# A change to a kernel

A Trainium2 kernel in raw Bass. Each change is traced through the code before it is run; then its result is given, and at the end why.

## The inputs

The reference program's inputs, by name, type and shape:

~~~text
x: float32 [1250, 512]
src: int32 [41250]
dst: int32 [41250]
edge_weight: float32 [41250]
L0_gnn_W1: float32 [512, 512]
L0_gnn_b1: float32 [512]
L0_gnn_W2: float32 [512, 512]
L0_gnn_b2: float32 [512]
L0_ffn_ln_scale: float32 [512]
L0_ffn_ln_bias: float32 [512]
L0_ffn_shared_in_w: float32 [2048, 512]
L0_ffn_shared_out_w: float32 [512, 1024]
L0_ffn_shared_out_b: float32 [512]
L0_ffn_expert_in_w: float32 [2048, 512]
L0_ffn_expert_out_weight: float32 [8, 512, 1024]
L0_ffn_expert_out_bias: float32 [8, 512]
L0_ffn_group_gate_w: float32 [2, 512]
L0_ffn_expert_gate_w: float32 [8, 512]
L0_ffn_group_bias: float32 [2]
L0_ffn_expert_bias: float32 [8]
~~~

## The kernel

This version passes the check below. Parts that the changes do not touch are left out, as marked.

~~~python
import concourse.bass as bass
from concourse import mybir
from contextlib import ExitStack
NODES, DIM, EDGES = 1250, 512, 41250
PT = 125
NT = NODES // PT
CT = DIM // 128
CH = 128
NCH = 324
CG = NCH // 3
DW = 16
NWIN = -(-NODES // DW)
DPAD = NWIN * DW
SLO = NODES // 2
HW2 = 313
SLP = 2 * HW2
KEYS = 2 * DW
NQ = 4
AHEAD = 2
NB = 4
HID = 1024
NE = 8
WS = 64.0
HS = 16.0
LNEPS = 1e-5
def gnn_ffn_kernel(nc, io, out, debug=None):
    f32, i32, i16 = mybir.dt.float32, mybir.dt.int32, mybir.dt.int16
    bf16, f16 = mybir.dt.bfloat16, mybir.dt.float16
    ALU = mybir.AluOpType
    ACT = mybir.ActivationFunctionType
    AX = mybir.AxisListType
    ds = bass.ds
    ctx = ExitStack()
    with ctx:
        size_of = {f32: 4, i32: 4, i16: 2, bf16: 2, f16: 2}
        base = 16512
        class Region:
            def __init__(self, start, size):
                self.at, self.end, self.start = start, start + size, start
            def __call__(self, name, shape, dt):
                n = size_of[dt]
                for s in shape[1:]:
                    n *= s
                t = nc.alloc_sbuf_tensor_at(name, shape, dt, offset=self.at)
                self.at += -(-n // 32) * 32
                assert self.at <= self.end, (name, self.at - self.start, self.end - self.start)
                return t
        def region(size):
            nonlocal base
            r = Region(base, size)
            base += size
            return r
        keep = region(20480 + 8704+256)
        slots = region(NE * 16384)
        share = region(40960)
        stage = region(212832 - base + 16512)
        def pb(name, banks=1, dt=f32):
            n = 512 * banks if dt == f32 else 1024 * banks
            return ctx.enter_context(nc.psum_tensor(name, [128, n], dt))
        def sem(name):
            return ctx.enter_context(nc.semaphore(name))
        x_sb = keep("x_sb", [PT, NT, DIM], f32)
        identf = keep("identf", [128, 128], f32)
        ident = keep("ident", [128, 128], f16)
        onesf = keep("onesf", [CG, NWIN], f32)
        AT_h = nc.alloc_sbuf_tensor_at("AT_h", [PT, NT, 2, DPAD], f16, offset=slots.start)
        AT_l = nc.alloc_sbuf_tensor_at("AT_l", [PT, NT, 2, DPAD], f16, offset=slots.start + NT * 2 * DPAD * 2)
        slots.at += NT * 2 * DPAD * 2 * 2
        e_src = share("e_src", [CH, NCH], i32)
        e_dst = share("e_dst", [CH, NCH], i32)
        e_w = share("e_w", [CH, NCH], f32)
        dst_c = share("dst_c", [CG, 3, CH], i32)
        slo_f = share("slo_f", [CH, NCH], f32)
        key_f = share("key_f", [CH, NCH], f32)
        wq = share("wq", [CH, NCH, NQ], bf16)
        scr0 = share("scr0", [CH, NCH], f32)
        scr1 = share("scr1", [CH, NCH], f32)
        oh_src = share("oh_src", [CH, NB * SLP], bf16)
        oh_key = share("oh_key", [CH, NB * 128], bf16)
        iota_s = share("iota_s", [CH, SLP], i16)
        iota_k = share("iota_k", [CH, NWIN * KEYS], i16)
        R = [share(f"R{i}", [128, SLP], f32) for i in range(2)]
        T = [slots(f"T{i}", [PT, 5 * 2 * KEYS], f32) for i in range(2)]
        comb = slots("comb", [128, 2 * KEYS], f32)
        tri = slots("tri", [128, 128], f32)
        dmm = slots("dmm", [CG, 6], f32)
        diag = slots("diag", [CG, 6, CG], f32)
        c_up = share("c_up", [NWIN, NCH], f32)
        c_dn = share("c_dn", [NWIN, NCH], f32)
        hit = slots("hit", [NWIN, NCH], f32)
        hit2 = slots("hit2", [NWIN, NCH], f32)
        wlim = slots("wlim", [NWIN, 2], f32)
        rcol = slots("rcol", [NWIN, 4], f32)
        pmark = keep("pmark", [1, 1], f32)
        amark = keep("amark", [1, 2], f32)
        scr_mark = keep("scr_mark", [1, 4], f32)
        rng = keep("rng", [1, NWIN * 4], i32)
        g_share = Region(share.start, 40960)
        xs = g_share("xs", [PT, NT, 2, DIM], f16)
        aggT = g_share("aggT", [128, CT, 2, NODES], f16)
        W = [slots(f"W{i}", [128, CT, 2, DIM], f16) for i in range(2)]
        xt = [slots(f"xt{i}", [PT, DIM], f32) for i in range(2)]
        raw = [stage(f"raw{i}", [128, 1024], f32) for i in range(2)]
        f_share = Region(share.start, 40960)
        zf = f_share("zf", [PT, NT, DIM], f32)
# ... lines 106 to 108 left out
        f_slots = Region(slots.start, NE * 16384)
# ... lines 110 to 136 left out
        e4 = [keep(f"e4_{i}", [PT, NT, 4], f32) for i in range(4)]
        r1 = [keep(f"r1_{i}", [PT, NT], f32) for i in range(5)]
        i4 = keep("i4", [PT, 4], f32)
        psR = [pb(f"psR{i}", 2) for i in range(2)]
        psT = [pb(f"psT{i}") for i in range(2)]
        psX = [pb(f"psX{i}") for i in range(2)]
        s_edge = [sem(f"s_edge{i}") for i in range(4)]
        s_const = sem("s_const")
        s_pc = sem("s_pc")
        s_vc = sem("s_vc")
# ... lines 147 to 151 left out
        oh_ready = sem("oh_ready")
        oh_free = sem("oh_free")
        r_full = sem("r_full")
        r_copied = sem("r_copied")
        t_full = sem("t_full")
        t_copied = sem("t_copied")
        at_hi = sem("at_hi")
        at_ready = sem("at_ready")
        s_dbg = sem("s_dbg")
        s_x = sem("s_x")
        s_bias = sem("s_bias")
        s_small = sem("s_small")
# ... lines 164 to 200 left out
        SPANS = [(0, 500), (500, 500), (1000, 250)]
        P_W, P_IN, P_OUT, P_EXP = 0, 4, 20, 24
        block = ctx.enter_context(nc.Block())
        @block.sync
        def _(sp):
            sp.dma_start(e_dst[:, :], io["e_dst"]).then_inc(s_edge[0], 16)
            sp.dma_start(dst_c[:, :, :], io["dst_c"]).then_inc(s_edge[1], 16)
            sp.dma_start(e_src[:, :], io["e_src"]).then_inc(s_edge[2], 16)
            sp.dma_start(e_w[:, :], io["e_w"]).then_inc(s_edge[3], 16)
            sp.dma_start(x_sb[:, :, :], io["x"]).then_inc(s_x, 16)
            for dst_t, name in ((b_bc[0], "b1"), (b_bc[1], "b2"), (gb10, "gb10")):
                sp.dma_start(dst_t[:, :], io[name].partition_broadcast(PT)).then_inc(s_small, 16)
            sp.dma_start(lnw[:, :, :], io["lnw"]).then_inc(s_small, 16)
            sp.dma_start(gate_raw[:, :, :], io["gate"]).then_inc(s_small, 16)
            def piece(i, p, src):
                if not isinstance(p, int) or p >= 2:
                    sp.wait_ge(w_lo, p - 1)
                sp.dma_start(raw[i][:, :], src).then_inc(s_w[i], 16)
            for p in range(P_EXP):
                name, q = ("gw", p) if p < P_IN else ("inw", p - P_IN) if p < P_OUT else ("outw", p - P_OUT)
                piece(p % 2, p, io[name][q])
            sp.wait_ge(w_lo, P_OUT + 1)
            sp.dma_start(bias9[:, :], io["bias9"]).then_inc(s_bias, 16)
            with sp.Fori(0, NE) as e:
                for q in range(4):
                    piece(q % 2, e * 4 + (P_EXP + q), io["expw"][ds(e, 1), q].rearrange("o p n -> (o p) n"))
            sp.wait_ge(s_final, NT)
            sp.dma_start(out.rearrange("(t p) n -> p t n", p=PT), x_sb[:, :, :]).then_inc(s_out, 16)
            sp.wait_ge(s_out, 16)
            if debug is not None:
                sp.wait_ge(at_ready, AHEAD + NWIN)
                sp.dma_start(debug["AT"][0], AT_h[:, :, :, :]).then_inc(s_dbg, 16)
                sp.dma_start(debug["AT"][1], AT_l[:, :, :, :]).then_inc(s_dbg, 16)
                sp.wait_ge(s_dbg, 32)
                sp.wait_ge(s_rng, 1)
                sp.dma_start(debug["rng"].rearrange("a (w k) -> a w k", k=4)[:, :, 0:3], rng[:, :].rearrange("a (w k) -> a w k", k=4)[:, :, 0:3]).then_inc(s_dbg, 16)
                sp.wait_ge(s_dbg, 48)
        @block.gpsimd
        def _(pool):
            g = nc.gpsimd
            g.memset(identf[:, :], 0.0).then_inc(s_pc, 1)
            g.memset(comb[:, :], 0.0).then_inc(s_pc, 1)
            g.memset(tri[:, :], 1.0).then_inc(s_pc, 1)
            g.memset(onesf[:, :], 1.0).then_inc(s_const, 1)
            pool.wait_ge(s_pc, 1)
            g.affine_select(out=identf[:, :], in_=identf[:, :], compare_op=ALU.not_equal, fill=1.0, base=0,
                            pattern=[[-1, 128]], channel_multiplier=1).then_inc(s_const, 1)
            pool.wait_ge(s_pc, 3)
            g.affine_select(out=tri[:, :], in_=tri[:, :], compare_op=ALU.is_gt, fill=0.0, base=0,
                            pattern=[[1, 128]], channel_multiplier=-1).then_inc(s_const, 1)
            g.iota(c_up[:, :], [[1, NCH]], base=1, channel_multiplier=0,
                   allow_small_or_imprecise_dtypes=True).then_inc(s_const, 1)
            g.iota(c_dn[:, :], [[-1, NCH]], base=NCH, channel_multiplier=0,
                   allow_small_or_imprecise_dtypes=True).then_inc(s_const, 1)
            g.iota(wlim[:, :], [[DW - 1, 2]], base=0, channel_multiplier=DW,
                   allow_small_or_imprecise_dtypes=True).then_inc(s_const, 1)
            g.iota(iota_s[:, :], [[1, SLP]], base=0, channel_multiplier=0,
                   allow_small_or_imprecise_dtypes=True).then_inc(s_const, 1)
            g.iota(iota_k[:, :], [[1, NWIN * KEYS]], base=0, channel_multiplier=0,
                   allow_small_or_imprecise_dtypes=True).then_inc(s_const, 1)
            g.iota(i4[:, :], [[-1, 4]], base=4, channel_multiplier=0,
                   allow_small_or_imprecise_dtypes=True).then_inc(s_const, 1)
            pool.wait_ge(s_pc, 2)
            cv = comb[:, :].rearrange("p (s m d) -> p m s d", s=2, m=2)
            n = 3
            for q in range(NQ):
                for s in range(2):
                    v = cv[:, 1 if q == NQ - 1 else 0, s, :]
                    last = g.affine_select(out=v, in_=v, compare_op=ALU.not_equal, fill=1.0,
                                           base=-(q * KEYS + s * DW), pattern=[[-1, DW]], channel_multiplier=1)
                    n += 1
                    last.then_inc(s_pc, 1)
                    pool.wait_ge(s_pc, n)
            g.tensor_copy(ident[:, :], identf[:, :]).then_inc(s_const, 1)
            def split(i, w):
                pool.wait_ge(t_copied, AHEAD + w + 1)
                src = T[i][:, :].rearrange("p (j m d) -> p j m d", m=2, d=DW)
                hi = AT_h[:, :, :, ds(w * DW, DW)]
                lo = AT_l[:, :, :, ds(w * DW, DW)]
                g.tensor_copy(hi, src).then_inc(at_hi, 1)
                pool.wait_ge(at_hi, w + 1)
                g.tensor_tensor(lo, src, hi, ALU.subtract).then_inc(at_ready, 1)
            g.memset(pmark[:, :], 0.0).then_inc(at_ready, AHEAD)
            split(0, 0)
            with pool.Fori(0, (NWIN - 1) // 2) as i:
                split(1, 2 * i + 1)
                split(0, 2 * i + 2)
        @block.vector
        def _(dve):
            v = nc.vector
            steps = [0]
            def link(ins):
                ins.then_inc(s_vc, 1)
                steps[0] += 1
                dve.wait_ge(s_vc, steps[0])
            def split_lo(i, p, dst):
                dve.wait_ge(w_hi, p + 1)
                v.scalar_tensor_tensor(dst[1], raw[i][:, :].rearrange("p (a n) -> p a n", a=dst[1].shape[1]), WS,
                                       dst[0], ALU.mult, ALU.subtract).then_inc(w_lo, 1)
            def rsqrt(vin, n, calls=[0]):
                vin.then_inc(s_sqin, 1)
                calls[0] += 1
                dve.wait_ge(s_sqin, calls[0])
                dve.wait_ge(s_sqout, calls[0])
                link(v.reciprocal(rx[:, 0:n], rw[:, 0:n]))
                link(v.tensor_tensor(rw[:, 0:n], rx[:, 0:n], rx[:, 0:n], ALU.mult))
                link(v.tensor_tensor(rw[:, 0:n], rw[:, 0:n], rv[:, 0:n], ALU.mult))
                link(v.tensor_scalar(rw[:, 0:n], rw[:, 0:n], -0.5, 1.5, ALU.mult, ALU.add))
                link(v.tensor_tensor(rx[:, 0:n], rx[:, 0:n], rw[:, 0:n], ALU.mult))
            def row_stats(src):
                for t in range(NT):
                    last = v.bn_stats(st6[:, t, :], src[:, t, :])
                link(last)
                for t in range(NT):
                    last = v.bn_aggr(mv[:, t, :], st6[:, t, :])
                link(last)
                rsqrt(v.tensor_scalar(rv[:, 0:NT], mv[:, :, 1], LNEPS, None, ALU.add), NT)
            dve.wait_ge(s_edge[1], 16)
            v.tensor_reduce(dmm[:, 0:3], dst_c[:, :, :], AX.X, ALU.min).then_inc(s_vc, 1)
            link(v.tensor_reduce(dmm[:, 3:6], dst_c[:, :, :], AX.X, ALU.max))
            steps[0] += 1
            dve.wait_ge(s_vc, steps[0])
            dve.wait_ge(s_const, 2)
            for k in range(6):
                v.tensor_scalar(diag[:, k, :], identf[0:CG, 0:CG], dmm[:, k:k + 1], None, ALU.mult).then_inc(s_dmm, 1)
            dve.wait_ge(s_edge[2], 16)
            dve.wait_ge(s_edge[0], 16)
            dlow, srcf, shi = scr0, scr1, slo_f
            v.tensor_single_scalar(dlow[:, :].bitcast(i32), e_dst[:, :], DW - 1, op=ALU.bitwise_and).then_inc(s_vc, 1)
            steps[0] += 1
            link(v.tensor_copy(srcf[:, :], e_src[:, :]))
# ... lines 332 to 335 left out
            dve.wait_ge(s_bc, 2)
            dve.wait_ge(s_const, 6)
            link(v.tensor_scalar(hit[:, :], psX[1][0:NWIN, 0:NCH], wlim[:, 0:1], None, ALU.is_ge))
            link(v.scalar_tensor_tensor(hit[:, :], psX[0][0:NWIN, 0:NCH], wlim[:, 1:2], hit[:, :], ALU.is_le, ALU.mult))
            v.tensor_tensor(hit2[:, :], hit[:, :], c_dn[:, :], ALU.mult).then_inc(s_vc, 1)
            steps[0] += 1
            link(v.tensor_tensor(hit[:, :], hit[:, :], c_up[:, :], ALU.mult))
            v.tensor_reduce(rcol[:, 0:1], hit2[:, :], AX.X, ALU.max).then_inc(s_vc, 1)
            steps[0] += 1
            link(v.tensor_reduce(rcol[:, 1:2], hit[:, :], AX.X, ALU.max))
            link(v.tensor_scalar(rcol[:, 2:3], rcol[:, 0:1], -1.0, float(NCH), ALU.mult, ALU.add))
            link(v.tensor_scalar(rcol[:, 2:3], rcol[:, 2:3], float(NCH - 3), None, ALU.min))
            link(v.tensor_tensor(rcol[:, 3:4], rcol[:, 1:2], rcol[:, 2:3], ALU.subtract))
            v.tensor_scalar(rcol[:, 3:4], rcol[:, 3:4], 3.0, None, ALU.max).then_inc(s_rcol, 1)
            dve.wait_ge(s_edge[3], 16)
            link(v.memset(wq[:, :, NQ - 1], 1.0))
            link(v.tensor_copy(wq[:, :, 0], e_w[:, :]))
            link(v.tensor_tensor(scr0[:, :], e_w[:, :], wq[:, :, 0], ALU.subtract))
            link(v.tensor_copy(wq[:, :, 1], scr0[:, :]))
            link(v.tensor_tensor(scr0[:, :], scr0[:, :], wq[:, :, 1], ALU.subtract))
            link(v.tensor_copy(wq[:, :, 2], scr0[:, :]))
            dve.wait_ge(s_rrow, 1)
            v.tensor_copy(rng[0:1, :].rearrange("p (w k) -> p k w", k=4)[:, 0:3, :],
                          psX[0][0:1, 0:3 * NWIN].rearrange("p (k w) -> p k w", k=3)).then_inc(s_rng, 1)
            dve.wait_ge(s_rng, 1)
            for p in range(P_IN):
# ... lines 362 to 366 left out
                                        ALU.subtract))
            link(v.memset(ones16[:, :], 1.0))
            dve.wait_ge(s_const, 10)
            v.memset(scr1[:, 0:1], 0.0).then_inc(oh_free, NB)
            with dve.Fori(0, NWIN) as w:
                c0 = dve.value_load(rng[0:1, ds(4 * w, 1)], min_val=0, max_val=NCH - 3)
                cnt = dve.value_load(rng[0:1, ds(4 * w + 1, 1)], min_val=3, max_val=NCH)
                n0 = dve.value_load(rng[0:1, ds(4 * w + 2, 1)], min_val=0, max_val=NCH * NWIN)
                with dve.Fori(0, cnt) as k:
                    c = dve.snap(c0 + k).with_bounds(min_val=0, max_val=NCH - 1)
                    slot = dve.snap((n0 + k) % NB, min_val=0, max_val=NB - 1)
                    dve.wait_ge(oh_free, n0 + k + 1)
                    v.tensor_scalar(oh_src[:, ds(slot * SLP, SLP)], iota_s[:, :], slo_f[:, ds(c, 1)], None,
                                    ALU.is_equal)
                    v.scalar_tensor_tensor(
                        oh_key[:, ds(slot * 128, 128)].rearrange("p (q k) -> p q k", q=NQ),
                        iota_k[:, ds(w * KEYS, KEYS)].unsqueeze(1).to_broadcast([CH, NQ, KEYS]),
                        key_f[:, ds(c, 1)],
                        wq[:, ds(c, 1), :].rearrange("p o q -> p (o q)").unsqueeze(2).to_broadcast([CH, NQ, KEYS]),
                        ALU.is_equal, ALU.mult).then_inc(oh_ready, 1)
            dve.wait_ge(s_x, 16)
            row_stats(x_sb)
            link(v.tensor_copy(rs[:, :], rx[:, 0:NT]))
# ... lines 390 to 398 left out
            def rows_lo(i, t, n):
                dve.wait_ge(xs_hi, n + 1)
                v.tensor_tensor(xs[:, ds(t, 1), 1, :].rearrange("p o n -> p (o n)"), xt[i][:, :],
                                xs[:, ds(t, 1), 0, :].rearrange("p o n -> p (o n)"), ALU.subtract).then_inc(xs_lo, 1)
            for t in range(NT):
                if t >= 2:
# ... lines 405 to 434 left out
            def in_piece(p):
                k, q = divmod(p - P_IN, 8)
                c, half = divmod(q, 2)
                wh = inW[1 - k][:, c:c + 1, :, half * 1024:half * 1024 + 1024]
                return wh[:, :, 0, :], wh[:, :, 1, :]
# ... lines 440 to 457 left out
            def flat_lo(t):
                dve.wait_ge(fl_hi, t + 1)
                v.tensor_tensor(flatT[:, :, 1, t * PT:(t + 1) * PT], vt[t % 2][:, :].rearrange("p (c n) -> p c n", c=CT),
                                flatT[:, :, 0, t * PT:(t + 1) * PT], ALU.subtract).then_inc(fl_lo, 1)
# ... lines 462 to 478 left out
            def wide(a):
                return a[:, :].unsqueeze(2).to_broadcast([PT, NT, 4])
# ... lines 481 to 495 left out
            def top(best, onehot):
                link(v.tensor_reduce(best[:, :], pr[:, :, :], AX.X, ALU.max))
                link(v.tensor_tensor(cand[:, :, :], pr[:, :, :], wide(best), ALU.is_equal))
                link(v.tensor_tensor(cand[:, :, :], cand[:, :, :], i4b, ALU.mult))
                link(v.tensor_reduce(den[:, :], cand[:, :, :], AX.X, ALU.max))
                link(v.tensor_tensor(onehot, cand[:, :, :], wide(den), ALU.is_equal))
# ... lines 502 to 539 left out
            def out_piece(slot, q):
                wh = outW[slot][:, 2 * q:2 * q + 2, :, :]
                return wh[:, :, 0, :], wh[:, :, 1, :]
# ... lines 543 to 554 left out
            def expert_tile(i, e, t, n):
                dve.wait_ge(out_full, 2 * NT + n + 1)
                dve.wait_ge(out_read, 2 * NT + n)
                xv = x_sb[:, ds(t, 1), :].rearrange("p o n -> p (o n)")
                return v.scalar_tensor_tensor(xv, psX[i][0:PT, :], comb8[:, ds(t, 1), ds(e, 1)].rearrange("p o n -> p (o n)"),
                                              xv, ALU.mult, ALU.add)
# ... lines 561 to 575 left out
        def _(pe):
            t = nc.tensor
            pe.wait_ge(s_dmm, 6)
            pe.wait_ge(s_const, 2)
            for k in range(6):
                last = t.matmul(psX[k // 3][0:NWIN, (k % 3) * CG:(k % 3 + 1) * CG], onesf[0:CG, 0:NWIN],
                                diag[:, k, :], start=True, stop=True)
                if k % 3 == 2:
                    last.then_inc(s_bc, 1)
            pe.wait_ge(s_rcol, 1)
            pe.wait_ge(s_const, 3)
            t.matmul(psX[0][0:1, 0:NWIN], rcol[:, 2:3], identf[0:NWIN, 0:NWIN], start=True, stop=True)
            t.matmul(psX[0][0:1, NWIN:2 * NWIN], rcol[:, 3:4], identf[0:NWIN, 0:NWIN], start=True, stop=True)
            t.matmul(psX[0][0:1, 2 * NWIN:3 * NWIN], rcol[:, 3:4], tri[0:NWIN, 0:NWIN], start=True,
                     stop=True).then_inc(s_rrow, 1)
            pe.wait_ge(s_rng, 1)
            pe.wait_ge(s_const, 10)
            def window(i, w):
                pe.wait_ge(r_copied, w + 1)
                cnt = pe.value_load(rng[0:1, ds(4 * w + 1, 1)], min_val=3, max_val=NCH)
                n0 = pe.value_load(rng[0:1, ds(4 * w + 2, 1)], min_val=0, max_val=NCH * NWIN)
                def step(k, start, stop):
                    slot = pe.snap((n0 + k) % NB, min_val=0, max_val=NB - 1)
                    pe.wait_ge(oh_ready, n0 + k + 1)
                    for h in range(2):
                        last = t.matmul(psR[i][:, h * 512:h * 512 + HW2], oh_key[:, ds(slot * 128, 128)],
                                        oh_src[:, ds(slot * SLP + h * HW2, HW2)], start=start, stop=stop)
                    last.then_inc(oh_free, 1)
                    return last
                step(0, True, False)
                with pe.Fori(1, cnt - 1) as k:
                    step(k, False, False)
                step(cnt - 1, False, True)
                t.matmul(psX[1][:, 0:1], ident[:, :], ident[:, 0:1], start=True, stop=True).then_inc(r_full, 1)
            def combine(i, w):
                pe.wait_ge(r_copied, AHEAD + w + 1)
                pe.wait_ge(t_copied, w + 1)
                for j in range(5):
                    last = t.matmul(psT[i][0:PT, j * 64:j * 64 + 64], R[i][:, j * PT:(j + 1) * PT], comb[:, :],
                                    start=True, stop=True)
                last.then_inc(t_full, 1)
            t.matmul(psX[1][:, 0:1], ident[:, :], ident[:, 0:1], start=True, stop=True).then_inc(t_full, AHEAD)
            window(0, 0)
            with pe.Fori(0, (NWIN - 1) // 2) as i:
                window(1, 2 * i + 1)
                combine(0, 2 * i)
                window(0, 2 * i + 2)
                combine(1, 2 * i + 1)
            combine(0, NWIN - 1)
            pe.wait_ge(at_ready, AHEAD + NWIN)
            with pe.Fori(0, NT) as j:
                for m in range(2):
                    for k in range(2 * NT):
                        A = (AT_h, AT_l)[k % 2]
                        last = t.matmul(psX[0][0:PT, ds(j + m * NT, 1)], A[:, k // 2, m, ds(j * PT, PT)],
                                        ones16[:, :], start=(k == 0), stop=(k == 2 * NT - 1))
            t.matmul(psX[1][:, 0:1], ident[:, :], ident[:, 0:1], start=True, stop=True).then_inc(s_deg, 1)
            def aggregate(layer):
                pe.wait_ge(xs_lo, (layer + 1) * NT)
# ... lines 635 to 745 left out
        def _(act):
            a = nc.scalar
            def split_hi(i, p, dst):
                act.wait_ge(s_w[i], (p // 2 + 1) * 16)
                a.activation(dst, raw[i][:, :].rearrange("p (a n) -> p a n", a=dst.shape[1]), ACT.Copy,
                             scale=WS).then_inc(w_hi, 1)
            for p in range(P_IN):
                split_hi(p % 2, p, W[p // 2][:, 2 * (p % 2):2 * (p % 2) + 2, 0, :])
            def evac_r(i, w):
                act.wait_ge(r_full, w + 1)
                act.wait_ge(t_full, w + 1)
                a.activation(R[i][:, :].rearrange("p (h s) -> p h s", h=2),
                             psR[i][:, :].rearrange("p (h s) -> p h s", h=2)[:, :, 0:HW2],
                             ACT.Copy).then_inc(r_copied, 1)
            def evac_t(i, w):
                act.wait_ge(t_full, AHEAD + w + 1)
                act.wait_ge(at_ready, w + 1)
                a.activation(T[i][:, :], psT[i][0:PT, 0:320], ACT.Copy).then_inc(t_copied, 1)
            act.wait_ge(s_const, 10)
            a.activation(amark[:, 0:1], ident[0:1, 0:1], ACT.Copy).then_inc(t_copied, AHEAD)
            a.activation(amark[:, 1:2], ident[0:1, 0:1], ACT.Copy).then_inc(r_copied, AHEAD)
            evac_r(0, 0)
            with act.Fori(0, (NWIN - 1) // 2) as i:
                evac_r(1, 2 * i + 1)
                evac_t(0, 2 * i)
                evac_r(0, 2 * i + 2)
                evac_t(1, 2 * i + 1)
            evac_t(0, NWIN - 1)
            def sqrt(n, calls):
                act.wait_ge(s_sqin, calls)
                a.activation(rw[:, 0:n], rv[:, 0:n], ACT.Sqrt).then_inc(s_sqout, 1)
            def rows_hi(layer):
                for t in range(NT):
                    act.wait_ge(xt_ready, layer * NT + t + 1)
                    a.activation(xs[:, t, 0, :], xt[t % 2][:, :], ACT.Copy).then_inc(xs_hi, 1)
            def agg_high(layer):
                for c in range(CT):
                    ps = agg_ps[c % 2]
                    act.wait_ge(agg_full, layer * CT + c + 1)
                    a.activation(aggT[:, c, 0, 0:1000].rearrange("p (a n) -> p a n", a=2),
                                 ps[0][:, :].rearrange("p (a n) -> p a n", a=2)[:, :, 0:500], ACT.Copy)
                    a.activation(aggT[:, c, 0, 1000:NODES], ps[1][:, 0:250], ACT.Copy).then_inc(agg_hi, 1)
            sqrt(NT, 1)
            sqrt(2 * NT, 2)
# ... lines 790 to 825 left out
            with act.Fori(0, NE // 2 - 1) as ep:
                for u in range(2):
                    act.wait_ge(out_full, ep * (2 * NT) + (2 * NT + (u + 1) * NT))
                    for q in range(4):
                        act.wait_ge(s_w[q % 2], ep * 64 + ((P_EXP + 8 + 4 * u + q) // 2 + 1) * 16)
                        a.activation(outW[1 + u][:, 2 * q:2 * q + 2, 0, :], raw[q % 2][:, :].rearrange("p (a n) -> p a n", a=2),
                                     ACT.Copy, scale=WS).then_inc(w_hi, 1)
_OUT_ROWS = NODES
DEBUG = False
def kernel(**inputs):
# ... lines 836 to 840 left out
    arrays, io = {}, {}
    def give(name, a):
        a = np.ascontiguousarray(a)
        arrays[f"in_{name}"] = a
        io[name] = nc.dram_tensor(f"in_{name}", a.shape, _mybir.dt.from_np(a.dtype), kind="ExternalInput").ap()
    def padded(a, fill):
        return np.concatenate([a, np.full(NCH * CH - EDGES, fill, a.dtype)])
    src, dst = padded(inputs["src"], 4000), padded(inputs["dst"], 2 * NODES)
    give("e_src", src.reshape(NCH, CH).T)
    give("e_dst", dst.reshape(NCH, CH).T)
    give("e_w", padded(inputs["edge_weight"], 0).reshape(NCH, CH).T)
    give("dst_c", dst.reshape(3, CG, CH).transpose(1, 0, 2))
    give("x", inputs["x"].reshape(NT, PT, DIM).transpose(1, 0, 2))
    give("b1", inputs["L0_gnn_b1"])
    give("b2", inputs["L0_gnn_b2"])
# ... lines 856 to 867 left out
    out = nc.dram_tensor("out_0_dram", (_OUT_ROWS, DIM), _mybir.dt.float32, kind="ExternalOutput").ap()
    dbg = None
    if DEBUG:
        at = nc.dram_tensor("dbg_AT", (2, PT, NT, 2, DPAD), _mybir.dt.float16, kind="ExternalOutput").ap()
        rg = nc.dram_tensor("dbg_rng", (1, NWIN * 4), _mybir.dt.int32, kind="ExternalOutput").ap()
# ... lines 873 to 877 left out
~~~

## The check

Each version is built for the chip and then run in the instruction-level simulator with its race detector on. The run must end, and the outputs must be finite and agree with the reference within bounds. A version can fail by a data race, a semaphore race, a deadlock, NaN or inf, wrong values, a read of memory that it has not written, or a refusal by the build. The simulator fills memory that was never written with NaN and refuses most reads of bytes that still belong to an earlier tile. The race detector takes semaphore waits and drains, with what follows from them, as order. Queue order serves between TensorE's matmuls and transposes, except in the row-tile case below; on another engine it does not order a compute instruction's write after an earlier compute instruction's read, whatever the distance. It also counts as data races, when nothing orders them, two engines on one PSUM bank and 32-partition quadrant, reads included; two matmuls from different row tiles of one tiling mode into one bank and quadrant; and two Pool instructions in which different Q7 cores both read or both write the same 16 partitions, the cores being counted from each operand's start partition. A wait on an engine's compute instruction covers its earlier compute instructions. Most reads of SBUF or PSUM bytes last written under another tensor's name are refused, padding included.

## Change 1, to the kernel above

~~~diff
--- before.py
+++ after.py
@@ -8,15 +8,20 @@
 CH = 128
 NCH = 324
 CG = NCH // 3
+GC = 3
+NG = NCH // GC
+NCP = NCH + GC
 DW = 16
 NWIN = -(-NODES // DW)
-DPAD = NWIN * DW
+DPAD = 1272
 SLO = NODES // 2
 HW2 = 313
 SLP = 2 * HW2
 KEYS = 2 * DW
 NQ = 4
 AHEAD = 2
+NOH = 9
+NKR = 3
 NB = 4
 HID = 1024
 NE = 8
@@ -50,7 +55,7 @@
             r = Region(base, size)
             base += size
             return r
-        keep = region(20480 + 8704+256)
+        keep = region(20480 + 8704 + 896)
         slots = region(NE * 16384)
         share = region(40960)
         stage = region(212832 - base + 16512)
@@ -66,40 +71,56 @@
         AT_h = nc.alloc_sbuf_tensor_at("AT_h", [PT, NT, 2, DPAD], f16, offset=slots.start)
         AT_l = nc.alloc_sbuf_tensor_at("AT_l", [PT, NT, 2, DPAD], f16, offset=slots.start + NT * 2 * DPAD * 2)
         slots.at += NT * 2 * DPAD * 2 * 2
-        e_src = share("e_src", [CH, NCH], i32)
-        e_dst = share("e_dst", [CH, NCH], i32)
-        e_w = share("e_w", [CH, NCH], f32)
-        dst_c = share("dst_c", [CG, 3, CH], i32)
-        slo_f = share("slo_f", [CH, NCH], f32)
-        key_f = share("key_f", [CH, NCH], f32)
-        wq = share("wq", [CH, NCH, NQ], bf16)
-        scr0 = share("scr0", [CH, NCH], f32)
-        scr1 = share("scr1", [CH, NCH], f32)
-        oh_src = share("oh_src", [CH, NB * SLP], bf16)
-        oh_key = share("oh_key", [CH, NB * 128], bf16)
+        prep = Region(share.at, 13000)
+        e_src = prep("e_src", [CH, NCP], i32)
+        e_dst = prep("e_dst", [CH, NCP], i32)
+        e_w = prep("e_w", [CH, NCP], f32)
+        scr0 = prep("scr0", [CH, NCP], f32)
+        scr1 = prep("scr1", [CH, NCP], f32)
+        c_up = prep("c_up", [NWIN, NCH], f32)
+        c_dn = prep("c_dn", [NWIN, NCH], f32)
+        oh_src = share("oh_src", [CH, NOH * SLP], bf16)
+        share.at = max(share.at, prep.at)
+        oh_key = share("oh_key", [CH, NKR * 4 * 128], bf16)
+        eq = share("eq", [CH, NKR, 4, KEYS], bf16)
+        key_g = share("key_g", [CH, NG, 4], f32)
+        slo_f = share("slo_f", [CH, NCP], f32)
+        key_f = share("key_f", [CH, NCP], f32)
+        wq = share("wq", [CH, NCP, NQ], bf16)
         iota_s = share("iota_s", [CH, SLP], i16)
         iota_k = share("iota_k", [CH, NWIN * KEYS], i16)
         R = [share(f"R{i}", [128, SLP], f32) for i in range(2)]
+        prep3 = Region(slots.at, 2560)
+        step_d = prep3("step_d", [CG, 3, CH], f32)
+        ends_f = prep3("ends_f", [1, 2, NG], f32)
         T = [slots(f"T{i}", [PT, 5 * 2 * KEYS], f32) for i in range(2)]
         comb = slots("comb", [128, 2 * KEYS], f32)
         tri = slots("tri", [128, 128], f32)
         dmm = slots("dmm", [CG, 6], f32)
+        dst_c = slots("dst_c", [CG, 3, CH + 1], i32)
+        viol = slots("viol", [CG, 2], f32)
+        vrow = slots("vrow", [1, 4], f32)
+        ones1 = slots("ones1", [1, 128], f32)
         diag = slots("diag", [CG, 6, CG], f32)
-        c_up = share("c_up", [NWIN, NCH], f32)
-        c_dn = share("c_dn", [NWIN, NCH], f32)
-        hit = slots("hit", [NWIN, NCH], f32)
-        hit2 = slots("hit2", [NWIN, NCH], f32)
+        prep2 = Region(slots.at, 4096)
+        hit = prep2("hit", [NWIN, NCH], f32)
+        hit2 = prep2("hit2", [NWIN, NCH], f32)
+        ends_i = prep2("ends_i", [1, 2, NG], i32)
+        base_f = prep2("base_f", [1, NG + 1], f32)
+        xt = [slots(f"xt{i}", [PT, DIM], f32) for i in range(2)]
         wlim = slots("wlim", [NWIN, 2], f32)
         rcol = slots("rcol", [NWIN, 4], f32)
+        marks = keep("marks", [1, 8], f32)
         pmark = keep("pmark", [1, 1], f32)
         amark = keep("amark", [1, 2], f32)
+        base_i = keep("base_i", [1, NG + 4], i32)
+        flag_i = keep("flag_i", [1, 1], i32)
         scr_mark = keep("scr_mark", [1, 4], f32)
         rng = keep("rng", [1, NWIN * 4], i32)
         g_share = Region(share.start, 40960)
         xs = g_share("xs", [PT, NT, 2, DIM], f16)
         aggT = g_share("aggT", [128, CT, 2, NODES], f16)
         W = [slots(f"W{i}", [128, CT, 2, DIM], f16) for i in range(2)]
-        xt = [slots(f"xt{i}", [PT, DIM], f32) for i in range(2)]
         raw = [stage(f"raw{i}", [128, 1024], f32) for i in range(2)]
         f_share = Region(share.start, 40960)
         zf = f_share("zf", [PT, NT, DIM], f32)
@@ -137,10 +158,11 @@
         e4 = [keep(f"e4_{i}", [PT, NT, 4], f32) for i in range(4)]
         r1 = [keep(f"r1_{i}", [PT, NT], f32) for i in range(5)]
         i4 = keep("i4", [PT, 4], f32)
+        print("SPACE", keep.end - keep.at, slots.end - slots.at, f_slots.end - f_slots.at, share.end-share.at, stage.end - stage.at)
         psR = [pb(f"psR{i}", 2) for i in range(2)]
         psT = [pb(f"psT{i}") for i in range(2)]
         psX = [pb(f"psX{i}") for i in range(2)]
-        s_edge = [sem(f"s_edge{i}") for i in range(4)]
+        s_edge = [sem(f"s_edge{i}") for i in range(5)]
         s_const = sem("s_const")
         s_pc = sem("s_pc")
         s_vc = sem("s_vc")
@@ -157,6 +179,20 @@
         t_copied = sem("t_copied")
         at_hi = sem("at_hi")
         at_ready = sem("at_ready")
+        s_viol = sem("s_viol")
+        g_start = sem("g_start")
+        s_base = sem("s_base")
+        s_bb = sem("s_bb")
+        s_flag = sem("s_flag")
+        g_oh = sem("g_oh")
+        g_eq = sem("g_eq")
+        g_q = sem("g_q")
+        g_sum = sem("g_sum")
+        g_rc = sem("g_rc")
+        g_comb = sem("g_comb")
+        g_hi = sem("g_hi")
+        g_lo = sem("g_lo")
+        g_zero = sem("g_zero")
         s_dbg = sem("s_dbg")
         s_x = sem("s_x")
         s_bias = sem("s_bias")
@@ -205,6 +241,7 @@
         def _(sp):
             sp.dma_start(e_dst[:, :], io["e_dst"]).then_inc(s_edge[0], 16)
             sp.dma_start(dst_c[:, :, :], io["dst_c"]).then_inc(s_edge[1], 16)
+            sp.dma_start(ends_i[:, :, :], io["ends"]).then_inc(s_edge[4], 16)
             sp.dma_start(e_src[:, :], io["e_src"]).then_inc(s_edge[2], 16)
             sp.dma_start(e_w[:, :], io["e_w"]).then_inc(s_edge[3], 16)
             sp.dma_start(x_sb[:, :, :], io["x"]).then_inc(s_x, 16)
@@ -272,19 +309,35 @@
                     last.then_inc(s_pc, 1)
                     pool.wait_ge(s_pc, n)
             g.tensor_copy(ident[:, :], identf[:, :]).then_inc(s_const, 1)
-            def split(i, w):
-                pool.wait_ge(t_copied, AHEAD + w + 1)
-                src = T[i][:, :].rearrange("p (j m d) -> p j m d", m=2, d=DW)
-                hi = AT_h[:, :, :, ds(w * DW, DW)]
-                lo = AT_l[:, :, :, ds(w * DW, DW)]
-                g.tensor_copy(hi, src).then_inc(at_hi, 1)
-                pool.wait_ge(at_hi, w + 1)
-                g.tensor_tensor(lo, src, hi, ALU.subtract).then_inc(at_ready, 1)
-            g.memset(pmark[:, :], 0.0).then_inc(at_ready, AHEAD)
-            split(0, 0)
-            with pool.Fori(0, (NWIN - 1) // 2) as i:
-                split(1, 2 * i + 1)
-                split(0, 2 * i + 2)
+            pool.wait_ge(s_flag, 1)
+            fast = pool.value_load(flag_i[0:1, 0:1])
+            with pool.If(fast > 0):
+                g.memset(AT_l[:, :, 1, :], 0.0).then_inc(g_zero, 1)
+                def keys(u, n):
+                    slot = u % NKR
+                    pool.wait_ge(g_eq, n + 1)
+                    pool.wait_ge(g_sum, n + 1)
+                    g.tensor_tensor(oh_key[:, slot * 512:(slot + 1) * 512].rearrange("p (c q k) -> p c q k", c=4, q=NQ),
+                                    eq[:, slot].unsqueeze(2).to_broadcast([CH, 4, NQ, KEYS]),
+                                    wq[:, ds(n * GC, 4), :].unsqueeze(3).to_broadcast([CH, 4, NQ, KEYS]),
+                                    ALU.mult).then_inc(g_q, 1)
+                with pool.Fori(0, NG // 6) as i:
+                    for u in range(6):
+                        keys(u, i * 6 + u)
+            with pool.Else():
+                def split(i, w):
+                    pool.wait_ge(t_copied, AHEAD + w + 1)
+                    src = T[i][:, :].rearrange("p (j m d) -> p j m d", m=2, d=DW)
+                    hi = AT_h[:, :, :, ds(w * DW, DW)]
+                    lo = AT_l[:, :, :, ds(w * DW, DW)]
+                    g.tensor_copy(hi, src).then_inc(at_hi, 1)
+                    pool.wait_ge(at_hi, w + 1)
+                    g.tensor_tensor(lo, src, hi, ALU.subtract).then_inc(at_ready, 1)
+                g.memset(pmark[:, :], 0.0).then_inc(at_ready, AHEAD)
+                split(0, 0)
+                with pool.Fori(0, (NWIN - 1) // 2) as i:
+                    split(1, 2 * i + 1)
+                    split(0, 2 * i + 2)
         @block.vector
         def _(dve):
             v = nc.vector
@@ -316,13 +369,28 @@
                 link(last)
                 rsqrt(v.tensor_scalar(rv[:, 0:NT], mv[:, :, 1], LNEPS, None, ALU.add), NT)
             dve.wait_ge(s_edge[1], 16)
-            v.tensor_reduce(dmm[:, 0:3], dst_c[:, :, :], AX.X, ALU.min).then_inc(s_vc, 1)
-            link(v.tensor_reduce(dmm[:, 3:6], dst_c[:, :, :], AX.X, ALU.max))
+            v.tensor_reduce(dmm[:, 0:3], dst_c[:, :, 0:CH], AX.X, ALU.min).then_inc(s_vc, 1)
+            link(v.tensor_reduce(dmm[:, 3:6], dst_c[:, :, 0:CH], AX.X, ALU.max))
             steps[0] += 1
             dve.wait_ge(s_vc, steps[0])
             dve.wait_ge(s_const, 2)
             for k in range(6):
                 v.tensor_scalar(diag[:, k, :], identf[0:CG, 0:CG], dmm[:, k:k + 1], None, ALU.mult).then_inc(s_dmm, 1)
+            link(v.tensor_tensor(step_d[:, :, :], dst_c[:, :, 1:CH + 1], dst_c[:, :, 0:CH], ALU.subtract))
+            link(v.tensor_reduce(viol[:, 0:1], step_d[:, :, :], AX.XY, ALU.min))
+            v.tensor_scalar(viol[:, 1:2], viol[:, 0:1], 0.0, None, ALU.is_lt).then_inc(s_viol, 1)
+            dve.wait_ge(s_edge[4], 16)
+            link(v.tensor_copy(ends_f[:, :, :], ends_i[:, :, :]))
+            link(v.memset(base_f[:, 0:1], 0.0))
+            link(v.memset(base_f[:, NG:NG + 1], float(NODES)))
+            link(v.tensor_scalar(base_f[:, 1:NG], ends_f[:, 0, 0:NG - 1], 1.0, None, ALU.add))
+            link(v.memset(ones1[:, :], 1.0))
+            v.tensor_copy(base_i[0:1, 0:NG], base_f[:, 0:NG]).then_inc(s_base, 1)
+            link(v.tensor_tensor(ends_f[:, 1, 0:NG - 1], ends_f[:, 0, 0:NG - 1], ends_f[:, 1, 0:NG - 1], ALU.is_ge))
+            link(v.tensor_tensor(ends_f[:, 0, :], base_f[:, 1:NG + 1], base_f[:, 0:NG], ALU.subtract))
+            link(v.tensor_reduce(vrow[:, 0:1], ends_f[:, 0, :], AX.X, ALU.max))
+            link(v.tensor_reduce(vrow[:, 1:2], ends_f[:, 1, 0:NG - 1], AX.X, ALU.max))
+            link(v.scalar_tensor_tensor(vrow[:, 2:3], vrow[:, 0:1], float(DW), vrow[:, 1:2], ALU.is_gt, ALU.add))
             dve.wait_ge(s_edge[2], 16)
             dve.wait_ge(s_edge[0], 16)
             dlow, srcf, shi = scr0, scr1, slo_f
@@ -354,6 +422,27 @@
             link(v.tensor_copy(wq[:, :, 1], scr0[:, :]))
             link(v.tensor_tensor(scr0[:, :], scr0[:, :], wq[:, :, 1], ALU.subtract))
             link(v.tensor_copy(wq[:, :, 2], scr0[:, :]))
+            dve.wait_ge(s_bb, 1)
+            bb = psX[1][:, 0:NG]
+            for part in range(2):
+                if part == 0:
+                    def cut(a):
+                        return a[:, 0:NCH].rearrange("p (g k) -> p g k", k=GC)
+                    kk, n = key_g[:, :, 0:GC], GC
+                else:
+                    def cut(a):
+                        return a[:, GC:NCP].rearrange("p (g k) -> p g k", k=GC)[:, :, 0:1]
+                    kk, n = key_g[:, :, GC:GC + 1], 1
+                rel = scr0[:, 0:NG * n].rearrange("p (g k) -> p g k", k=n)
+                fit = scr1[:, 0:NG * n].rearrange("p (g k) -> p g k", k=n)
+                link(v.tensor_tensor(rel, cut(e_dst), bb.unsqueeze(2).to_broadcast([CH, NG, n]), ALU.subtract))
+                link(v.tensor_scalar(fit, rel, 0.0, None, ALU.is_ge))
+                link(v.scalar_tensor_tensor(fit, rel, float(DW), fit, ALU.is_lt, ALU.mult))
+                link(v.tensor_scalar(kk, cut(e_src), float(SLO), float(DW), ALU.is_ge, ALU.mult))
+                link(v.tensor_tensor(kk, kk, rel, ALU.add))
+                link(v.scalar_tensor_tensor(kk, kk, 1.0, fit, ALU.add, ALU.mult))
+            link(v.tensor_tensor(vrow[:, 3:4], psX[1][0:1, 500:501], vrow[:, 2:3], ALU.add))
+            link(v.tensor_scalar(flag_i[:, :], vrow[:, 3:4], 0.5, None, ALU.is_lt))
             dve.wait_ge(s_rrow, 1)
             v.tensor_copy(rng[0:1, :].rearrange("p (w k) -> p k w", k=4)[:, 0:3, :],
                           psX[0][0:1, 0:3 * NWIN].rearrange("p (k w) -> p k w", k=3)).then_inc(s_rng, 1)
@@ -368,22 +457,64 @@
             link(v.memset(ones16[:, :], 1.0))
             dve.wait_ge(s_const, 10)
             v.memset(scr1[:, 0:1], 0.0).then_inc(oh_free, NB)
-            with dve.Fori(0, NWIN) as w:
-                c0 = dve.value_load(rng[0:1, ds(4 * w, 1)], min_val=0, max_val=NCH - 3)
-                cnt = dve.value_load(rng[0:1, ds(4 * w + 1, 1)], min_val=3, max_val=NCH)
-                n0 = dve.value_load(rng[0:1, ds(4 * w + 2, 1)], min_val=0, max_val=NCH * NWIN)
-                with dve.Fori(0, cnt) as k:
-                    c = dve.snap(c0 + k).with_bounds(min_val=0, max_val=NCH - 1)
-                    slot = dve.snap((n0 + k) % NB, min_val=0, max_val=NB - 1)
-                    dve.wait_ge(oh_free, n0 + k + 1)
-                    v.tensor_scalar(oh_src[:, ds(slot * SLP, SLP)], iota_s[:, :], slo_f[:, ds(c, 1)], None,
-                                    ALU.is_equal)
-                    v.scalar_tensor_tensor(
-                        oh_key[:, ds(slot * 128, 128)].rearrange("p (q k) -> p q k", q=NQ),
-                        iota_k[:, ds(w * KEYS, KEYS)].unsqueeze(1).to_broadcast([CH, NQ, KEYS]),
-                        key_f[:, ds(c, 1)],
-                        wq[:, ds(c, 1), :].rearrange("p o q -> p (o q)").unsqueeze(2).to_broadcast([CH, NQ, KEYS]),
-                        ALU.is_equal, ALU.mult).then_inc(oh_ready, 1)
+            v.memset(marks[:, 0:1], 0.0).then_inc(g_lo, AHEAD)
+            v.memset(marks[:, 1:2], 0.0).then_inc(g_q, NKR)
+            v.memset(marks[:, 2:3], 0.0).then_inc(g_sum, NKR)
+            v.memset(marks[:, 3:4], 0.0).then_inc(g_rc, AHEAD)
+            v.memset(marks[:, 4:5], 0.0).then_inc(g_hi, 1)
+            v.memset(marks[:, 5:6], 0.0).then_inc(g_start, 1)
+            v.memset(scr1[:, 1:2], 0.0).then_inc(s_flag, 1)
+            fast = dve.value_load(flag_i[0:1, 0:1])
+            def source(slot, c):
+                v.tensor_scalar(oh_src[:, slot * SLP:(slot + 1) * SLP], iota_s[:, :], slo_f[:, ds(c, 1)], None,
+                                ALU.is_equal).then_inc(g_oh, 1)
+            def group(u, n):
+                dve.wait_ge(g_sum, n + 2)
+                for k in range(1, GC + 1):
+                    source((u * GC + k) % NOH, n * GC + k)
+                dve.wait_ge(g_q, n + 1)
+                v.tensor_tensor(eq[:, u % NKR], iota_k[:, 1:KEYS + 1].unsqueeze(1).to_broadcast([CH, 4, KEYS]),
+                                key_g[:, ds(n, 1), :].rearrange("p o c -> p (o c)").unsqueeze(2).to_broadcast(
+                                    [CH, 4, KEYS]), ALU.is_equal).then_inc(g_eq, 1)
+            def low(i, n, b):
+                dve.wait_ge(g_hi, n + 2)
+                dve.wait_ge(g_lo, n + AHEAD)
+                v.tensor_tensor(AT_l[:, :, 0, ds(b, DW)],
+                                psT[i][0:PT, 0:320].rearrange("p (j m d) -> p m j d", m=2, d=DW)[:, 0],
+                                AT_h[:, :, 0, ds(b, DW)], ALU.subtract).then_inc(g_lo, 1)
+            def base(eng, n):
+                return eng.value_load(base_i[0:1, ds(n, 1)]).with_bounds(min_val=0, max_val=NODES)
+            with dve.If(fast > 0):
+                dve.wait_ge(g_start, 1)
+                source(0, 0)
+                for n in range(3):
+                    group(n, n)
+                with dve.Fori(0, (NG - 6) // 6) as i:
+                    for u in range(6):
+                        group(u + 3, i * 6 + (u + 3))
+                        low(u % 2, i * 6 + u, base(dve, i * 6 + u))
+                for n in range(NG - 3, NG):
+                    group(n, n)
+                    low((n - 3) % 2, n - 3, base(dve, n - 3))
+                for n in range(NG - 3, NG):
+                    low(n % 2, n, base(dve, n))
+            with dve.Else():
+                with dve.Fori(0, NWIN) as w:
+                    c0 = dve.value_load(rng[0:1, ds(4 * w, 1)], min_val=0, max_val=NCH - 3)
+                    cnt = dve.value_load(rng[0:1, ds(4 * w + 1, 1)], min_val=3, max_val=NCH)
+                    n0 = dve.value_load(rng[0:1, ds(4 * w + 2, 1)], min_val=0, max_val=NCH * NWIN)
+                    with dve.Fori(0, cnt) as k:
+                        c = dve.snap(c0 + k).with_bounds(min_val=0, max_val=NCH - 1)
+                        slot = dve.snap((n0 + k) % NB, min_val=0, max_val=NB - 1)
+                        dve.wait_ge(oh_free, n0 + k + 1)
+                        v.tensor_scalar(oh_src[:, ds(slot * SLP, SLP)], iota_s[:, :], slo_f[:, ds(c, 1)], None,
+                                        ALU.is_equal)
+                        v.scalar_tensor_tensor(
+                            oh_key[:, ds(slot * 128, 128)].rearrange("p (q k) -> p q k", q=NQ),
+                            iota_k[:, ds(w * KEYS, KEYS)].unsqueeze(1).to_broadcast([CH, NQ, KEYS]),
+                            key_f[:, ds(c, 1)],
+                            wq[:, ds(c, 1), :].rearrange("p o q -> p (o q)").unsqueeze(2).to_broadcast([CH, NQ, KEYS]),
+                            ALU.is_equal, ALU.mult).then_inc(oh_ready, 1)
             dve.wait_ge(s_x, 16)
             row_stats(x_sb)
             link(v.tensor_copy(rs[:, :], rx[:, 0:NT]))
@@ -582,7 +713,11 @@
                                 diag[:, k, :], start=True, stop=True)
                 if k % 3 == 2:
                     last.then_inc(s_bc, 1)
+            pe.wait_ge(s_viol, 1)
             pe.wait_ge(s_rcol, 1)
+            pe.wait_ge(s_base, 1)
+            t.matmul(psX[1][0:1, 500:501], viol[:, 1:2], onesf[0:CG, 0:1], start=True, stop=True)
+            t.matmul(psX[1][:, 0:NG], ones1[:, :], base_f[:, 0:NG], start=True, stop=True).then_inc(s_bb, 1)
             pe.wait_ge(s_const, 3)
             t.matmul(psX[0][0:1, 0:NWIN], rcol[:, 2:3], identf[0:NWIN, 0:NWIN], start=True, stop=True)
             t.matmul(psX[0][0:1, NWIN:2 * NWIN], rcol[:, 3:4], identf[0:NWIN, 0:NWIN], start=True, stop=True)
@@ -614,15 +749,49 @@
                     last = t.matmul(psT[i][0:PT, j * 64:j * 64 + 64], R[i][:, j * PT:(j + 1) * PT], comb[:, :],
                                     start=True, stop=True)
                 last.then_inc(t_full, 1)
-            t.matmul(psX[1][:, 0:1], ident[:, :], ident[:, 0:1], start=True, stop=True).then_inc(t_full, AHEAD)
-            window(0, 0)
-            with pe.Fori(0, (NWIN - 1) // 2) as i:
-                window(1, 2 * i + 1)
-                combine(0, 2 * i)
-                window(0, 2 * i + 2)
-                combine(1, 2 * i + 1)
-            combine(0, NWIN - 1)
-            pe.wait_ge(at_ready, AHEAD + NWIN)
+            pe.wait_ge(s_flag, 1)
+            fast = pe.value_load(flag_i[0:1, 0:1])
+            def sums(u, n):
+                pe.wait_ge(g_oh, n * GC + (GC + 1))
+                pe.wait_ge(g_q, n + (NKR + 1))
+                pe.wait_ge(g_rc, n + 1)
+                for k in range(GC + 1):
+                    c = (u * GC + k) % NOH
+                    for h in range(2):
+                        last = t.matmul(psR[u % 2][:, h * 512:h * 512 + HW2],
+                                        oh_key[:, (u % NKR) * 512 + k * 128:(u % NKR) * 512 + (k + 1) * 128],
+                                        oh_src[:, c * SLP + h * HW2:c * SLP + (h + 1) * HW2], start=(k == 0),
+                                        stop=(k == GC))
+                last.then_inc(g_sum, 1)
+            def parts(i, n):
+                pe.wait_ge(g_rc, n + (AHEAD + 1))
+                pe.wait_ge(g_lo, n + 1)
+                for j in range(5):
+                    last = t.matmul(psT[i][0:PT, j * 64:j * 64 + 64], R[i][:, j * PT:(j + 1) * PT], comb[:, :],
+                                    start=True, stop=True)
+                last.then_inc(g_comb, 1)
+            with pe.If(fast > 0):
+                sums(0, 0)
+                with pe.Fori(0, (NG - 6) // 6) as i:
+                    for u in range(6):
+                        sums(u + 1, i * 6 + (u + 1))
+                        parts(u % 2, i * 6 + u)
+                for n in range(NG - 6, NG - 1):
+                    sums(n + 1, n + 1)
+                    parts(n % 2, n)
+                parts(1, NG - 1)
+                pe.wait_ge(g_lo, AHEAD + NG)
+                pe.wait_ge(g_zero, 1)
+            with pe.Else():
+                t.matmul(psX[1][:, 0:1], ident[:, :], ident[:, 0:1], start=True, stop=True).then_inc(t_full, AHEAD)
+                window(0, 0)
+                with pe.Fori(0, (NWIN - 1) // 2) as i:
+                    window(1, 2 * i + 1)
+                    combine(0, 2 * i)
+                    window(0, 2 * i + 2)
+                    combine(1, 2 * i + 1)
+                combine(0, NWIN - 1)
+                pe.wait_ge(at_ready, AHEAD + NWIN)
             with pe.Fori(0, NT) as j:
                 for m in range(2):
                     for k in range(2 * NT):
@@ -761,16 +930,41 @@
                 act.wait_ge(t_full, AHEAD + w + 1)
                 act.wait_ge(at_ready, w + 1)
                 a.activation(T[i][:, :], psT[i][0:PT, 0:320], ACT.Copy).then_inc(t_copied, 1)
-            act.wait_ge(s_const, 10)
-            a.activation(amark[:, 0:1], ident[0:1, 0:1], ACT.Copy).then_inc(t_copied, AHEAD)
-            a.activation(amark[:, 1:2], ident[0:1, 0:1], ACT.Copy).then_inc(r_copied, AHEAD)
-            evac_r(0, 0)
-            with act.Fori(0, (NWIN - 1) // 2) as i:
-                evac_r(1, 2 * i + 1)
-                evac_t(0, 2 * i)
-                evac_r(0, 2 * i + 2)
-                evac_t(1, 2 * i + 1)
-            evac_t(0, NWIN - 1)
+            act.wait_ge(s_flag, 1)
+            fast = act.value_load(flag_i[0:1, 0:1])
+            def copy_sums(i, n):
+                act.wait_ge(g_sum, n + (NKR + 1))
+                a.activation(R[i][:, :].rearrange("p (h s) -> p h s", h=2),
+                             psR[i][:, :].rearrange("p (h s) -> p h s", h=2)[:, :, 0:HW2],
+                             ACT.Copy).then_inc(g_rc, 1)
+            def high(i, n, b):
+                act.wait_ge(g_comb, n + 1)
+                act.wait_ge(g_hi, n + 1)
+                a.activation(AT_h[:, :, :, ds(b, DW)], psT[i][0:PT, 0:320].rearrange("p (j m d) -> p j m d", m=2, d=DW),
+                             ACT.Copy).then_inc(g_hi, 1)
+            def act_base(n):
+                return act.value_load(base_i[0:1, ds(n, 1)]).with_bounds(min_val=0, max_val=NODES)
+            with act.If(fast > 0):
+                copy_sums(0, 0)
+                with act.Fori(0, (NG - 6) // 6) as i:
+                    for u in range(6):
+                        copy_sums((u + 1) % 2, i * 6 + (u + 1))
+                        high(u % 2, i * 6 + u, act_base(i * 6 + u))
+                for n in range(NG - 6, NG - 1):
+                    copy_sums((n + 1) % 2, n + 1)
+                    high(n % 2, n, act_base(n))
+                high(1, NG - 1, act_base(NG - 1))
+            with act.Else():
+                act.wait_ge(s_const, 10)
+                a.activation(amark[:, 0:1], ident[0:1, 0:1], ACT.Copy).then_inc(t_copied, AHEAD)
+                a.activation(amark[:, 1:2], ident[0:1, 0:1], ACT.Copy).then_inc(r_copied, AHEAD)
+                evac_r(0, 0)
+                with act.Fori(0, (NWIN - 1) // 2) as i:
+                    evac_r(1, 2 * i + 1)
+                    evac_t(0, 2 * i)
+                    evac_r(0, 2 * i + 2)
+                    evac_t(1, 2 * i + 1)
+                evac_t(0, NWIN - 1)
             def sqrt(n, calls):
                 act.wait_ge(s_sqin, calls)
                 a.activation(rw[:, 0:n], rv[:, 0:n], ACT.Sqrt).then_inc(s_sqout, 1)
@@ -844,12 +1038,15 @@
         arrays[f"in_{name}"] = a
         io[name] = nc.dram_tensor(f"in_{name}", a.shape, _mybir.dt.from_np(a.dtype), kind="ExternalInput").ap()
     def padded(a, fill):
-        return np.concatenate([a, np.full(NCH * CH - EDGES, fill, a.dtype)])
+        return np.concatenate([a, np.full(NCP * CH - EDGES, fill, a.dtype)])
     src, dst = padded(inputs["src"], 4000), padded(inputs["dst"], 2 * NODES)
-    give("e_src", src.reshape(NCH, CH).T)
-    give("e_dst", dst.reshape(NCH, CH).T)
-    give("e_w", padded(inputs["edge_weight"], 0).reshape(NCH, CH).T)
-    give("dst_c", dst.reshape(3, CG, CH).transpose(1, 0, 2))
+    give("e_src", src.reshape(NCP, CH).T)
+    give("e_dst", dst.reshape(NCP, CH).T)
+    give("e_w", padded(inputs["edge_weight"], 0).reshape(NCP, CH).T)
+    by_chunk = np.concatenate([dst.reshape(NCP, CH)[:NCH], dst.reshape(NCP, CH)[1:NCH + 1, :1]], axis=1)
+    give("dst_c", by_chunk.reshape(3, CG, CH + 1).transpose(1, 0, 2))
+    by_group = dst.reshape(NCP // GC, GC, CH)
+    give("ends", np.stack([by_group[:NG, GC - 1, CH - 1], by_group[1:NG + 1, 0, CH - 1]])[None])
     give("x", inputs["x"].reshape(NT, PT, DIM).transpose(1, 0, 2))
     give("b1", inputs["L0_gnn_b1"])
     give("b2", inputs["L0_gnn_b2"])
~~~

### Trace

**1. The hunks in order.**
- Constants: GC=3, NG=108, NCP=327, DPAD=1272, NOH=9, NKR=3.
- `keep` grows by 640 bytes and takes marks, base_i and flag_i.
- `share`: prep tensors (e_src, e_dst, e_w, scr0, scr1, c_up, c_dn) lie under oh_src. oh_key is larger; eq and key_g are new.
- `slots`: step_d and ends_f lie under T; hit, hit2, ends_i and base_f in prep2; new dst_c shape, viol, vrow, ones1; xt moved.
- A fifth s_edge and fourteen semaphores are added.
- SP: a DMA of ends.
- Pool: If/Else; the fast arm zeroes AT_l m=1 and builds oh_key.
- DVE: violation, base and flag arithmetic, key_g, marks, the fast arm `group`/`low`, and the old arm in Else.
- PE: two matmuls into psX[1], the fast arm `sums`/`parts`.
- ACT: the fast arm `copy_sums`/`high`.
- Host: padding to 327 chunks, dst_c with 129 columns, ends.

**2. Space.** share: oh_src 11296 (prep 9184 beneath it), oh_key 3072 → 14368, eq 768 → 15136, key_g 1728 → 16864, slo_f and key_f 1312 each → 19488, wq 2624 → 22112, iota_s 1280, iota_k 5056 → 28448, R 2×2528 → 33504, under 40960. slots: AT 101760, T 2560, comb 256, tri 512, dmm 32, dst_c 1568, viol 32, vrow 32, ones1 512, diag 2592 → 109856; prep2 uses 3936 of 4096; xt 4096 → 113952; wlim and rcol 64; W 16384 → 130400, under 131072. prep3 uses 2400 of 2560. keep adds 32+448+32=512 within 640 more. These fit. The stage region's contents are partly unseen, and it shrinks by 640.

**3. Which arm runs?** The flag needs dst sorted (viol sum 0), every base step ≤ 16, and no node running past the next group's first chunk. A group has 384 edges; 41250/1250 is 33 edges a node, so a group spans about 11.6 nodes. With sorted dst the flag is 1. The fast arm is built for exactly such inputs, so it is traced as the one taken.

**4. Flag and base arithmetic.** `viol` is written with s_viol and PE waits for it. base_f and ones1 are linked before s_base. The bb matmul writes psX[1] after DVE's reads of it, since PE waits s_rcol. DVE waits s_bb before reading psX[1], while PE's next matmuls go to psX[0], another bank. flag_i is linked before `v.memset(scr1[:, 1:2], 0.0).then_inc(s_flag, 1)`, so all three other engines' value_loads follow it. Closed.

**5. Does oh_src overwrite prep bytes still in use?** All reads of e_src, e_dst, e_w and scr are linked before the marks, and `dve.wait_ge(g_start, 1)` covers the earlier instructions. The one later writer is the scr1[:, 1:2] memset, bytes 5252–5256; oh_src slot 4 (bytes 5008–6260) is written over it at group 1. That is a write after a write on one engine, several instructions later. The Trainium skill does not say how the detector would take it; it remains a minor open point.

**6. Ring of oh_src, eq, oh_key.** group(n) writes chunks 3n+1..3n+3; chunk 3n+3 replaces 3n−6, last read by sums(n−2). `dve.wait_ge(g_sum, n + 2)` with initial 3 means sums(n−2) has finished. For n=2 it needs 4, so sums(0). eq: `g_q ≥ n+1` means keys(n−3) is done. oh_key: Pool's `g_sum ≥ n+1` means sums(n−3) is done. sums(n) waits g_oh 3n+4: source(0) plus 3(n+1) is 3n+4. These hold.

**7. Deadlock?** Start: group 0 and 1 run on marks; keys(0) makes g_q 4; sums(0) needs g_oh 4, g_q 4, g_rc 1 (marks give 2); it makes g_sum 4, and group 2 goes on. group(3) needs g_sum 5, sums(1), which needs g_rc 2. parts(0) needs g_rc 3 from copy_sums(0) and g_lo 1 (initial 2). Middle, n=50: group(53) needs sums(51); sums(51) follows parts(49), which needs g_lo 50, so low(47). low(47) precedes group(51) on DVE. No cycle. End: Fori covers 17×6=102 trips, then the tails, 108 low, high and parts. PE's final g_lo is 110 = AHEAD+NG.

**8. Indices.** b ≤ 1250, b+16 = 1266 ≤ 1272. key_g uses chunk 324 of 327. wq reads n·3..+4, at most 325. In bounds.

**9. PSUM psT.** parts(n) overwrites psT[n%2] after g_lo n+1, which means low(n−2) is done; low(n) itself waits `g_hi, n + 2`, meaning high(n) is done. Closed for PSUM.

**10. AT_h columns.** Groups write 16 columns each but advance by about 12, so neighbouring groups overlap. ACT: `a.activation(AT_h[:, :, :, ds(b, DW)], ...)` in high(n). DVE: low(n) reads `AT_h[:, :, 0, ds(b, DW)]`. Question: is high(n+1) held until low(n) has read the shared columns?

Take bases about 0, 12, 24. low(0) reads columns 0–15; high(1) writes 12–27, sharing 12–15 in m=0.
- high(1) waits `g_comb ≥ 2` (parts(1)) and `g_hi ≥ 2` (high(0)).
- parts(1) waits `g_rc ≥ 4` (copy_sums(1)) and `g_lo ≥ 2`, which the mark alone meets.
- Before high(1), ACT does copy_sums(2), waiting g_sum 6, sums(2). That needs g_oh 10 and g_q 6, i.e. group(2) and keys(2).
- On DVE low(0) comes after group(3), so group(2) does not imply low(0).

Nothing orders low(0) before high(1).

Middle trip, n=50: high(51) needs parts(51), which needs `g_lo ≥ 52`, only low(49). copy_sums(52) needs sums(52), hence group(52), which precedes low(49) on DVE. low(50) stays free. In the other direction low(50) waits g_hi 52, high(50) only; high(51) would be g_hi 53. So low(50)'s read and high(51)'s write of the same bytes have no order.

The two-bank handshake protects psT only; AT_h has no second copy. Two engines, one SBUF range: an unordered read and write.

**11. Do values suffer?** The shared columns of AT_l are rewritten by low(n+1) from the final AT_h, so the result could still be right. The race remains for the detector.

**12. Remaining places.** AT_l: low is self-ordered by `g_lo, n + AHEAD`; Pool's memset touches m=1 only, and PE waits g_zero. high is self-ordered by g_hi. g_q, g_sum, g_rc and g_lo get their DVE marks before s_flag, so other engines' increments follow.

**13. Weighing.** The forecast is a data race on AT_h between DVE's low(n) and ACT's high(n+1). It arises wherever a base step is under 16, which the input's density makes nearly every group, provided the fast arm runs. The scr1 overwrite is weaker. No deadlock, space or value fault was found.

Verdict before the run: it fails with a data race (chance of passing: 10 in 100).

### Result

The version failed with a data race.

~~~text
RaceCondition: Single-core race (core 0)
WRITE(oh_src_62) without proper synchronization with prior op WRITE(scr1_59) which is DVE instruction #74, but this WRITE is only synchronized with DVE instructions through #73.
Prior Instruction I-592 : DVE Memset out=[dt.float32@scr1_59_set+1:[[327, 128], [1, 1]]] mode=Const constant=0  update:S[s_flag]++1
Current Instruction I-606 : DVE TensorScalarPtr wait:S[g_sum]>=3 out=[dt.bfloat16@oh_src_62_set+2504:[[5634, 128], [1, 626]]] in=[dt.int16@iota_s_69_set:[[626, 128], [1, 626]], dt.float32@slo_f_66_set+4:[[327, 128], [1, 1]]] op0=AluOpType.is_equal reverse0=False op1=AluOpType.bypass reverse1=False apply_transpose=False is_tensor_scalar_addr=False is_scalar_tensor_tensor=False is_tensor_tensor_scan=False negate_second_output=False  update:S[g_oh]++1
~~~

## Trying a fix

Step 5 names this fault: prior instruction #74 is the `s_flag` memset of `scr1[:, 1:2]`, and group 1's slot 4, at element 2504, overwrites it with only #73 covered. `marks[:, 6:7]` is free. Step 10's `AT_h` race also needs `high(n)` to await `low(n-1)`.

~~~diff
--- before.py
+++ after.py
@@ -464,5 +464,5 @@
             v.memset(marks[:, 4:5], 0.0).then_inc(g_hi, 1)
             v.memset(marks[:, 5:6], 0.0).then_inc(g_start, 1)
-            v.memset(scr1[:, 1:2], 0.0).then_inc(s_flag, 1)
+            v.memset(marks[:, 6:7], 0.0).then_inc(s_flag, 1)
             fast = dve.value_load(flag_i[0:1, 0:1])
             def source(slot, c):
@@ -941,4 +941,5 @@
                 act.wait_ge(g_comb, n + 1)
                 act.wait_ge(g_hi, n + 1)
+                act.wait_ge(g_lo, n + AHEAD)
                 a.activation(AT_h[:, :, :, ds(b, DW)], psT[i][0:PT, 0:320].rearrange("p (j m d) -> p j m d", m=2, d=DW),
                              ACT.Copy).then_inc(g_hi, 1)
~~~

Nothing lies over `marks`, so the last `scr1` write is now covered by `g_start`. `low(n-1)` brings `g_lo` to `n + 2`, exactly what `high(n)` awaits. `low(n-1)` follows `group(n+2)`, which needs `sums(n)`, already behind `copy_sums(n+1)`, so no cycle is added. No space is added. The remaining risk is a further fault in the fast arm or in lines left out. Chance of passing: 77 in 100.

The patched version passed the check.

The pass confirms that the moved write and the added wait together give no reported race, deadlock or wrong values in the simulator; the patched version was not run on a chip. Only the `ACT` wait adds an order; the moved memset just leaves the shared bytes. The pass does not prove that the `AT_h` hunk was needed, since it was never tested alone. The patch cures the byte overlap by moving the dummy write, and gives up the overlap of `high(n)` with `low(n-1)`, even where a base step of 16 leaves no shared columns. The kept `g_hi` wait adds no order.

## Why change 1 failed

The check decides it: waits and drains count as order, and the message shows that DVE queue position did not order these two writes. In the first kernel `scr1` and `oh_src` shared no bytes.

Probably only the checker objects to this pair. The Trainium skill's PSUM page calls the VectorE queue strict FIFO, and its VectorE page reports that one intervening DVE op removed a same-engine stale read; five stand here.

The trace in hindsight. The right outcome was reached by the wrong cause: step 10's `AT_h` pair decided the verdict, but the message names the pair of step 5. Step 5 had the exact bytes and slot, then called it "a minor open point". Step 13 is false in "The scr1 overwrite is weaker": it is the race that stopped the run. The result settles step 5's doubt about write after write on DVE.

Step 10's counts hold: `low(50)` waits for g_hi 52, and `high(51)` reaches g_lo 52 only through `parts(51)`, meaning `low(49)`. No message shows that race. The patched version lacks it, since `act.wait_ge(g_lo, n + AHEAD)` makes `high(n)` follow `low(n-1)`. Step 11's harmless values were not run alone. Step 3's choice of arm rested on assumed sorted input, and the message shows the fast arm reached.

To carry over. When scratch tensors are laid under a new buffer, find the last read and the last write of each scratch byte, dummy semaphore memsets included, and check that before the buffer's first write to that byte a wait counts that instruction or, where it is a compute instruction, a later compute instruction on its engine, or that a drain covers it, even on the same DVE queue.
